# A change to a kernel

A Trainium2 kernel in raw Bass. Each change is traced through the code before it is run; then its result is given, and at the end why.

## The inputs

From the reference program:

~~~python
kernel_name = 'mk_perceiver_d2_seqx_r4_3369b1'
~~~

The reference program's inputs, by name, type and shape:

~~~text
x: float32 [2, 256, 256]
ctx_768: float32 [2, 4096, 192]
L0_xattn_Wq: float32 [256, 1024]
L0_xattn_Wk: float32 [192, 1024]
L0_xattn_Wv: float32 [192, 1024]
L0_xattn_Wo: float32 [1024, 256]
L0_xattn_bo: float32 [256]
L0_xattn_q_down: float32 [256, 32]
L0_xattn_q_up: float32 [32, 1024]
L0_xattn_q_alpha: float32 [1]
L0_xattn_k_down: float32 [192, 32]
L0_xattn_k_up: float32 [32, 1024]
L0_xattn_k_alpha: float32 [1]
L0_xattn_v_down: float32 [192, 32]
L0_xattn_v_up: float32 [32, 1024]
L0_xattn_v_alpha: float32 [1]
L0_xattn_o_down: float32 [1024, 32]
L0_xattn_o_up: float32 [32, 256]
L0_xattn_o_alpha: float32 [1]
L0_xattn_Wk_ipa: float32 [192, 1024]
L0_xattn_Wv_ipa: float32 [192, 1024]
L0_attn_W_in: float32 [1288, 256]
L0_attn_b_in: float32 [1288]
L0_attn_conv_w: float32 [768, 4]
L0_attn_conv_b: float32 [768]
L0_attn_dt_bias: float32 [8]
L0_attn_A_log: float32 [8]
L0_attn_D: float32 [8]
L0_attn_norm_w: float32 [512]
L0_attn_W_out: float32 [256, 512]
L0_attn_b_out: float32 [256]
L0_ffn_gate_w: float32 [8, 256]
L0_ffn_w_gate: float32 [8, 128, 256]
L0_ffn_w_up: float32 [8, 128, 256]
L0_ffn_w_down: float32 [8, 256, 128]
L1_xattn_Wq: float32 [256, 256]
L1_xattn_bq: float32 [256]
L1_xattn_Wk: float32 [192, 256]
L1_xattn_bk: float32 [256]
L1_xattn_Wv: float32 [192, 256]
L1_xattn_bv: float32 [256]
L1_xattn_Wo: float32 [256, 256]
L1_xattn_bo: float32 [256]
L1_xattn_ln_gamma: float32 [256]
L1_xattn_ln_beta: float32 [256]
L1_attn_w_q: float32 [256, 256]
L1_attn_w_k: float32 [256, 256]
L1_attn_w_v: float32 [256, 256]
L1_attn_w_o: float32 [256, 256]
L1_ffn_gate_w: float32 [8, 256]
L1_ffn_beta: float32 [8]
L1_ffn_gate_proj_w: float32 [8, 256, 512]
L1_ffn_up_proj_w: float32 [8, 256, 512]
L1_ffn_down_proj_w: float32 [8, 512, 256]
L1_ffn_shared_gate_w: float32 [1, 256, 512]
L1_ffn_shared_up_w: float32 [1, 256, 512]
L1_ffn_shared_down_w: float32 [1, 512, 256]
~~~

## The kernel

This version passes the check below. Parts that the changes do not touch are left out, as marked.

~~~python
from contextlib import ExitStack
import numpy as np
import concourse.bass as bass
from concourse import mybir
from concourse.alu_op_type import AluOpType as ALU
F32 = mybir.dt.float32
F32R = mybir.dt.float32r
U32 = mybir.dt.uint32
ACT = mybir.ActivationFunctionType
AX = mybir.AxisListType.X
P = 128
B = 2
L = 256
D = 256
T = B * L
TT = T // P
# ... lines 17 to 23 left out
class Core:
    def __init__(self, nc, ctx, args):
# ... lines 26 to 28 left out
        self.ident = self.sbuf(ctx, "ident", [P, P])
        self.ones = self.sbuf(ctx, "ones", [P, P])
        self.psum = ctx.enter_context(nc.psum_tensor("psum_banks", [P, 8, BANK], F32))
    def sbuf(self, ctx, name, shape, dtype=F32, side=None):
        return ctx.enter_context(self.nc.sbuf_tensor(self.unused(name), shape, dtype, side=side or "left"))
    def sem(self, ctx, name, lasting=False):
        semaphore = (self.program if lasting else ctx).enter_context(self.nc.semaphore(self.unused(name)))
        if not lasting:
            assert semaphore.num not in self.counted, "a semaphore that hasn't been cleared since its last use"
            self.counted.add(semaphore.num)
        return semaphore
    def clear_semaphores(self):
# ... lines 41 to 43 left out
        with self.nc.Block() as block:
            @block.gpsimd
            def _(pool):
                for first, last in zip(firsts, lasts):
# ... lines 48 to 54 left out
def setup(core, meanwhile):
    nc = core.nc
    with ExitStack() as ctx:
        x_in = core.sem(ctx, "x_in")
        zeroed = core.sem(ctx, "zeroed")
        with nc.Block() as block:
# ... lines 61 to 67 left out
            def _(pool):
                pool.memset(core.ident[:, :], 0.0).then_inc(zeroed, 1)
                pool.memset(core.ones[:, :], 1.0)
                pool.wait_ge(zeroed, 1)
                pool.affine_select(out=core.ident[:, :], in_=core.ident[:, :], compare_op=ALU.not_equal, fill=1.0,
                                   base=0, pattern=[[-1, P]], channel_multiplier=1)
def layernorm_transposed(core, xnT, tag, meanwhile=None):
    nc, psum = core.nc, core.psum
    with ExitStack() as ctx:
# ... lines 77 to 88 left out
        with nc.Block() as block:
# ... lines 90 to 116 left out
            def _(pe):
                for t in range(TT):
                    pe.wait_ge(xn_ready, t + 1)
                    for c in range(DC):
                        last = pe.transpose(psum[:, c, t * P:(t + 1) * P], xn[:, t, c * P:(c + 1) * P],
                                            core.ident[:, :])
# ... lines 123 to 159 left out
def l0_weights(core, w_parts, s, wk, wv, parts_stored):
    nc, psum = core.nc, core.psum
    wq, raw, up, down, alpha = s.wq, s.raw, s.up, s.down, s.alpha
    with ExitStack() as ctx:
# ... lines 164 to 173 left out
        with nc.Block() as block:
# ... lines 175 to 180 left out
            def _(pe):
                for semaphore, count in s.loads:
                    pe.wait_ge(semaphore, count)
                for i in range(6):
                    last = pe.transpose(psum[0:RANK, i // 4, i % 4 * P:(i % 4 + 1) * P], down[:, i, :], core.ident[:, :])
# ... lines 186 to 224 left out
def l0_queries(core, wq, xnT, qT, last, tokens):
    nc, psum = core.nc, core.psum
    with ExitStack() as ctx:
        q_done = core.sem(ctx, "q_done")
        q_kept = core.sem(ctx, "q_kept")
        with nc.Block() as block:
            @block.sync
            def _(sp):
                for dst, src in last.pairs:
                    sp.dma_start(dst, src).then_inc(last.arrived, 16)
                for step in range(tokens.SLOTS):
                    tokens.start(sp, step)
# ... lines 237 to 272 left out
def l0_last_weights_and_context(core, last, qT, p_ipaT, parts_stored, first_w, tokens, started, cA_hi, cA_lo, cB):
    nc, psum = core.nc, core.psum
    HK = H0 * IPA
    G, SLOTS, STEPS_C = tokens.G, tokens.SLOTS, tokens.STEPS
    tok, wA, wB = last.tok, last.wA, last.wB
    with ExitStack() as ctx:
# ... lines 279 to 284 left out
        top = core.sbuf(ctx, "s_ipa_max", [P, TT * H0])
# ... lines 286 to 303 left out
        with nc.Block() as block:
            @block.sync
            def _(sp):
# ... lines 307 to 310 left out
                for i in range(started, STEPS_C):
                    if i >= SLOTS:
                        sp.wait_ge(turned, i - SLOTS + 1)
                    tokens.start(sp, i)
# ... lines 315 to 318 left out
            def _(pe):
                def turn(i):
                    pe.wait_ge(tokens.arrived[i % SLOTS], 32 * (i // SLOTS + 1))
# ... lines 322 to 324 left out
                    turn_tokens(pe, core, 2 * (i % 2), tokens.tok[:, i % SLOTS, :, :]).then_inc(turned, 1)
                pe.wait_ge(last.arrived, 16 * len(last.pairs))
                pe.transpose(psum[:, 4, 0:B * IPA], tok[:, 0:P], core.ident[0:B * IPA, 0:B * IPA])
                pe.transpose(psum[0:CB, 4, B * IPA:2 * B * IPA], tok[:, P:CD],
                             core.ident[0:B * IPA, 0:B * IPA]).then_inc(tok_turned, 1)
                turn(0)
# ... lines 331 to 337 left out
                turn(1)
                pe.wait_ge(k_ready, 4)
                for b in range(B):
# ... lines 341 to 344 left out
                    turn(2 + b)
                for t in range(TT):
                    pe.wait_ge(sT_kept, t // 2 + 1)
                    done = pe.transpose(psum[:, 4, t * HK:(t + 1) * HK], sT[:, t * P:(t + 1) * P], core.ident[0:HK, 0:HK])
                done.then_inc(s_done, 1)
                for i in range(4, STEPS_C - 1):
                    turn(i)
                pe.wait_ge(soft, 5)
                for t in range(TT):
                    done = pe.transpose(psum[0:HK, 5, t * P:(t + 1) * P],
                                        e[:, t * H0:(t + 1) * H0, :].rearrange("p h k -> p (h k)"), core.ident[:, :])
                done.then_inc(p_turned, 1)
                turn(STEPS_C - 1)
            @block.vector
            def _(dve):
# ... lines 360 to 389 left out
                dve.tensor_reduce(top[:, :], sp, AX, ALU.max).then_inc(soft, 1)
                dve.wait_ge(soft, 1)
                dve.tensor_tensor(s[:, :, :], sp, top[:, :, None].to_broadcast([P, TT * H0, IPA]),
# ... lines 393 to 444 left out
def turn_tokens(pe, core, bank, tok):
    for g in range(4):
        for w in range(2):
            last = pe.transpose(core.psum[:, bank + w, g * P:(g + 1) * P], tok[:, g, w * P:(w + 1) * P], core.ident[:, :])
# ... lines 449 to 454 left out
        self.core, self.b = core, b
# ... lines 456 to 458 left out
        rows = slice(step * self.G * P, (step + 1) * self.G * P)
# ... lines 460 to 462 left out
FIRST_STEP = -1
LAST_STEP = UNITS * STEPS
# ... lines 465 to 478 left out
def steps_of_pieces():
    first, second, top, behind = ({g: [] for g in range(FIRST_STEP, LAST_STEP)} for _ in range(4))
    for m in range(1, UNITS):
        for c in range(CHUNKS):
            if (m, c) != (1, 0):
                second[key_step(m, c)].append(("keys", m, c))
            for i in range(2):
                top[max_step(m, c, i)].append(("max", m, c, i))
# ... lines 487 to 493 left out
    return first, second, top, behind
# ... lines 495 to 500 left out
def l0_attention(core, keep, late, first_w, cA_hi, cA_lo, cB, qT, p_ipaT):
# ... lines 502 to 507 left out
    first, second, top, behind = steps_of_pieces()
    in_bank0 = [("keys", 1, 0)] + [p for g in range(FIRST_STEP, LAST_STEP) for p in first[g] + second[g] + behind[g]]
    before_in_bank0 = dict(zip(in_bank0, [("keys", 0, CHUNKS - 2)] + in_bank0))
    wide = nc.dram_tensor("ctx_second_wide", (N, 2 * P), F32, kind="Internal").ap()
    with ExitStack() as ctx:
# ... lines 513 to 518 left out
        neg_max = core.sbuf(ctx, "neg_max", [P, 4])
# ... lines 520 to 525 left out
        sem = lambda n: core.sem(ctx, n)
# ... lines 527 to 570 left out
        with nc.Block() as block:
# ... lines 572 to 669 left out
            def _(dve):
# ... lines 671 to 705 left out
                def maxima(m):
                    dve.wait_ge(m_read, (m + 1) * CHUNKS * 2)
                    dve.tensor_reduce(neg_max[:, :], part_max[:, :, :, :].rearrange("p h t c -> p (h t) c"), AX,
# ... lines 709 to 768 left out
                for g in range(FIRST_STEP, LAST_STEP):
# ... lines 770 to 774 left out
                    for piece in top[g][:1] + second[g] + top[g][1:] if maximum_first(g) else second[g] + top[g]:
# ... lines 776 to 797 left out
            def _(pe):
# ... lines 799 to 806 left out
                def prepare(piece, alone=False):
# ... lines 808 to 849 left out
                    if kind in ("turn_a", "turn_b"):
                        c, part = piece[2], cA_lo if kind == "turn_a" else cB
                        pe.wait_ge(tok_in[c % 4], (c // 4 + 1) * 32)
                        for g in range(CHUNK // P):
                            tile = slice(c * CHUNK + g * P, c * CHUNK + (g + 1) * P)
                            last = pe.transpose(psum[:, bank, g * P:(g + 1) * P], part[:, tile].bitcast(F32), core.ident[:, :])
                        last.then_inc(turned, 1)
                def spread_maxima(m):
                    pe.wait_ge(max_ready, m + 1)
                    for i in range(2):
                        for h in range(2):
                            at = 2 * h + i
                            last = pe.matmul(psum[rows(h), 1, i * P:(i + 1) * P], neg_max[:, at:at + 1].to_broadcast([P, HD0]),
                                             core.ident[:, :], start=True, stop=True, tile_position=(0, HD0 * h))
# ... lines 864 to 918 left out
                def output_part(step):
                    ident = core.ident
                    if 1 <= step <= 8:
                        pe.wait_ge(o_kept, step)
                    if step in (0, 1):
                        if step == 0:
                            pe.wait_ge(wo_in, 16 * len(o.wo_pairs))
                        for i in range(4):
                            last = pe.transpose(psum[0:RANK, 0, i * P:(i + 1) * P], o.down[:, 4 * step + i, :], ident[:, :])
# ... lines 928 to 933 left out
                    if step == 6:
                        pe.wait_ge(ipa_in, 16 * len(o.ipa_pairs))
                        pe.transpose(psum[:, 0, 0:B * IPA], o.tok[:, 0:P], ident[0:B * IPA, 0:B * IPA])
                        pe.transpose(psum[0:CB, 0, B * IPA:2 * B * IPA], o.tok[:, P:CD],
                                     ident[0:B * IPA, 0:B * IPA]).then_inc(o_turned, 1)
# ... lines 939 to 972 left out
                for g in range(FIRST_STEP, LAST_STEP):
# ... lines 974 to 988 left out
                    for piece in top[g][:1]:
# ... lines 990 to 992 left out
                    for piece in top[g][1:]:
# ... lines 994 to 1002 left out
def l0_cross_attention(core, keep):
# ... lines 1004 to 1006 left out
    with ExitStack() as attention, ExitStack() as late:
# ... lines 1008 to 1011 left out
        with ExitStack() as early:
# ... lines 1013 to 1017 left out
            tokens = ContextLoads(core, early, 0)
# ... lines 1019 to 1022 left out
            l0_queries(core, w_qkv.wq, xnT, qT, last, tokens)
            l0_last_weights_and_context(core, last, qT, p_ipaT, parts_stored, first_w, tokens, tokens.SLOTS, cA_hi, cA_lo, cB)
# ... lines 1025 to 1034 left out
def turned_weights(core, items, tag, loads):
    nc, psum = core.nc, core.psum
    with ExitStack() as ctx:
        turned = core.sem(ctx, tag + "_w_turned")
        kept = [core.sem(ctx, f"{tag}_w_kept{i}") for i in range(2)]
        with nc.Block() as block:
            @block.tensor
            def _(pe):
                for semaphore, count in loads:
                    pe.wait_ge(semaphore, count)
                for i, (src, dst) in enumerate(items):
# ... lines 1046 to 1048 left out
                    pe.transpose(psum[0:cols, i % 8, 0:rows], src, core.ident[0:rows, 0:rows]).then_inc(turned, 1)
            @block.scalar
            def _(act):
                for i, (src, dst) in enumerate(items):
# ... lines 1053 to 1057 left out
            def _(dve):
                for i, (src, dst) in enumerate(items):
# ... lines 1060 to 1063 left out
def start_loads(core, ctx, pairs, tag):
# ... lines 1065 to 1078 left out
    return [(semaphore, 16 * len(lot)) for semaphore, lot in zip(arrived, lots)]
# ... lines 1080 to 1173 left out
def ssm_scan(core, s):
    nc, psum = core.nc, core.psum
    UNITS = B * SH
    with ExitStack() as ctx:
# ... lines 1178 to 1197 left out
        with nc.Block() as block:
# ... lines 1199 to 1213 left out
            def _(pe):
# ... lines 1215 to 1220 left out
                for t in range(TT):
                    if t >= 2:
                        pe.wait_ge(x_ready, t - 1)
                    for c in range(XT):
                        last = pe.transpose(psum[:, 2 + t % 2, c * P:(c + 1) * P], s.xbc[:, c, t * P:(t + 1) * P],
                                            core.ident[:, :])
# ... lines 1227 to 1387 left out
def l0_state_space(core, s):
    with ExitStack() as ctx:
# ... lines 1390 to 1398 left out
        items = [(s.w_in[:, t, c * P:(c + 1) * P], s.w_inT[:, c, t * P:(t + 1) * P])
                 for t in range(full) for c in range(DC)]
        items += [(s.w_in[0:SH, full, c * P:(c + 1) * P], s.w_inT[:, c, full * P:DPROJ]) for c in range(DC)]
        items += [(s.w_out[:, r, c * P:(c + 1) * P], s.w_outT[:, c, r * P:(r + 1) * P])
                  for r in range(DC) for c in range(XT)]
        turned_weights(core, items, "ssm", s.loads)
# ... lines 1405 to 1409 left out
def route(core, xnT, gate_w, beta, top, weight, tag):
    nc, psum = core.nc, core.psum
    with ExitStack() as ctx:
# ... lines 1413 to 1420 left out
        index_f = core.sbuf(ctx, tag + "_index_f", [P, TT, top])
        e = core.sbuf(ctx, tag + "_exp_logit", [P, TT, EX])
        sigmoid = core.sbuf(ctx, tag + "_sigmoid", [P, TT, EX])
        chosen = core.sbuf(ctx, tag + "_chosen", [P, top, TT, EX])
# ... lines 1425 to 1436 left out
        with nc.Block() as block:
# ... lines 1438 to 1447 left out
            def _(pe):
                pe.wait_ge(gate_in, loads)
                for c in range(DC):
                    last = pe.transpose(psum[:, 0, c * EX:(c + 1) * EX], gate[:, c * P:(c + 1) * P],
                                        core.ident[0:EX, 0:EX])
# ... lines 1453 to 1464 left out
            def _(dve):
# ... lines 1466 to 1488 left out
                dve.tensor_copy(index_f[:, :, :], index[:, :, 0:top]).then_inc(index_ready, 1)
# ... lines 1490 to 1494 left out
                for k in range(top):
                    for t in range(TT):
                        out = weight[:, t, :] if top == 1 else chosen[:, k, t, :]
                        dve.scalar_tensor_tensor(out, number[:, :], index_f[:, t, k:k + 1], sigmoid[:, t, :],
                                                 ALU.is_equal, ALU.mult).then_inc(picked, 1)
                if top == 2:
                    dve.wait_ge(picked, top * TT)
# ... lines 1502 to 1512 left out
def l0_mixture(core, s):
    nc, psum, a = core.nc, core.psum, core.args
    with ExitStack() as ctx:
# ... lines 1516 to 1519 left out
        items = []
        for e in range(EX):
            items += [(s.raw[:, k, e, c * P:(c + 1) * P], gate_upT[:, e, k, c, :]) for k in range(2) for c in range(DC)]
            items += [(s.raw_down[:, e, c, :], downT[:, e, c * P:(c + 1) * P]) for c in range(DC)]
        turned_weights(core, items, "moe0", s.loads)
        layernorm_transposed(core, xnT, "moe0")
        route(core, xnT, a["L0_ffn_gate_w"], None, 1, weight, "moe0")
        with ExitStack() as late:
# ... lines 1528 to 1540 left out
            with nc.Block() as block:
                @block.tensor
                def _(pe):
                    for t in range(TT):
                        last = pe.transpose(psum[0:EX, 0, t * P:(t + 1) * P], weight[:, t, :], core.ident[:, :])
                    last.then_inc(turned, 1)
                    pe.wait_ge(weightT_ready, 1)
                    def spread_weight(e):
                        if e >= 1:
                            pe.wait_ge(xs_ready, e)
                        pe.matmul(psum[:, 1, :], core.ident[0:EX, e:e + 1].to_broadcast([EX, P]), weightT[:, :],
# ... lines 1552 to 1614 left out
def fetch_expert(s, engine, slot, sources, at):
    for dst, src, k in zip((s.w_gu[:, slot, 0], s.w_gu[:, slot, 1], s.wd[:, slot]), sources, (DC, DC, MT)):
# ... lines 1617 to 1777 left out
H1, HD1 = 16, 16
GROUP = 4
GROUPS = H1 // GROUP
GD = GROUP * HD1
VW = HD1 + 1
HEAD_PAIRS = H1 // 2
SCALE1 = HD1 ** -0.5
NORM_EPS = 1e-12
def l1x_queries(core, s):
    nc, psum = core.nc, core.psum
    with ExitStack() as ctx:
# ... lines 1789 to 1795 left out
        q_hi = core.sbuf(ctx, "q1_normed_hi", [P, TT, H1, HD1], F32R)
        qn = core.sbuf(ctx, "q1_parts", [P, TT, H1, 4, HD1])
# ... lines 1798 to 1806 left out
        with nc.Block() as block:
            @block.tensor
            def _(pe):
# ... lines 1810 to 1814 left out
                for t in range(TT):
                    pe.wait_ge(qn_ready, 2 * t + 2)
                    for pair in range(HEAD_PAIRS):
                        last = pe.transpose(psum[:, pair, t * P:(t + 1) * P],
                                            qn[:, t, 2 * pair:2 * pair + 2, :, :].rearrange("p h a d -> p (h a d)"),
                                            core.ident[:, :])
# ... lines 1821 to 1825 left out
            def _(dve):
# ... lines 1827 to 1836 left out
                for t in range(TT):
                    dve.tensor_scalar(q_hi[:, t, :, :], s.Qp[:, t, :].rearrange("p (h d) -> p h d", d=HD1),
                                      norm[:, t:t + 1], None, ALU.mult).then_inc(q_hi_ready, 1)
                for t in range(TT):
                    dve.wait_ge(q_hi_ready, t + 1)
                    dve.tensor_copy(qn[:, t, :, 0:2, :],
                                    q_hi[:, t, :, None, :].bitcast(F32).to_broadcast([P, H1, 2, HD1])).then_inc(qn_ready, 1)
                    dve.scalar_tensor_tensor(qn[:, t, :, 2, :], s.Qp[:, t, :].rearrange("p (h d) -> p h d", d=HD1),
# ... lines 1845 to 1847 left out
                for pair in range(0, HEAD_PAIRS, 2):
                    dve.tensor_copy(s.q_parts[:, pair, :], psum[:, pair, :])
            @block.scalar
            def _(act):
# ... lines 1852 to 1857 left out
                for pair in range(1, HEAD_PAIRS, 2):
# ... lines 1859 to 1890 left out
def l1x_keys_values(core, b, s, keys, values, inv_norm, k_ready):
    nc, psum = core.nc, core.psum
    G = 4
    with ExitStack() as ctx:
# ... lines 1895 to 1900 left out
        sem = lambda n: core.sem(ctx, n)
# ... lines 1902 to 1915 left out
        with nc.Block() as block:
            @block.gpsimd
            def _(pool):
                pool.memset(values[:, :, :, :, HD1], 1.0)
# ... lines 1920 to 1938 left out
            def _(pe):
                passes = ((0, cA_hi), (1, cA_hi), (0, cA_lo), (2, cB), (3, cB))
                def turn(c, slot, i):
# ... lines 1942 to 1972 left out
                def chunk(c, slot, after, first=False):
                    project_keys(c, slot)
                    if after:
                        turn(c + 1, *after)
# ... lines 1977 to 1980 left out
                turn(0, 0, 0)
# ... lines 1982 to 1990 left out
            def _(act):
# ... lines 1992 to 1997 left out
                def keys_hi(c, d):
                    act.wait_ge(k_done, c * 2 + d + 1)
                    for half in range(2):
                        rows = slice(GD * half, GD * (half + 1))
# ... lines 2002 to 2023 left out
            def _(dve):
# ... lines 2025 to 2034 left out
                def keys_lo(c, d):
                    for half in range(2):
                        rows, other = slice(GD * half, GD * (half + 1)), slice(GD * (1 - half), GD * (2 - half))
# ... lines 2038 to 2042 left out
                def keep_values(c):
                    for half in range(2):
                        dve.wait_ge(v_done, c * 2 + half + 1)
                        for j in range(2):
                            last = dve.tensor_tensor(
                                values[:, :, bass.ds(c * G + 2 * half + j, 1), :, 0:HD1].rearrange("p g a h d -> p (g a) h d"),
                                psum[:, 4 + half, j * D:(j + 1) * D].rearrange("p (g h d) -> p g h d", h=GROUP, d=HD1),
                                s.bv[:, :].rearrange("p (g h d) -> p g h d", h=GROUP, d=HD1), ALU.add)
# ... lines 2051 to 2077 left out
def load_key_pairs(sp, s, keys, g, half, k_ready):
    cols = slice(half * HT * P, (half + 1) * HT * P)
    for r in range(GROUP):
        hi, lo = GD * (g % 2) + HD1 * r, GD * (1 - g % 2) + HD1 * r
        for i, row in enumerate((hi, lo, hi)):
            to = GD * (r % 2) + HD1 * i
            sp.dma_start(s.k_pairs[to:to + HD1, half, r // 2, :].bitcast(F32),
                         keys[row:row + HD1, g, cols].bitcast(F32)).then_inc(k_ready[half], 16)
def l1x_attention(core, b, s, keys, inv_norm, k_ready):
# ... lines 2087 to 2089 left out
    with ExitStack() as ctx:
        probs = core.sbuf(ctx, "probs1", [P, 4, GROUP, L])
        sem = lambda n: core.sem(ctx, n)
# ... lines 2093 to 2096 left out
        with nc.Block() as block:
# ... lines 2098 to 2118 left out
            def _(pe):
                def scores(step):
# ... lines 2121 to 2126 left out
                    for pair in range(2):
                        for h in range(2):
                            rows = slice(GD * h, GD * (h + 1))
# ... lines 2130 to 2150 left out
def l1x_output(core, s):
    nc, psum = core.nc, core.psum
    with ExitStack() as ctx:
        inv = core.sbuf(ctx, "o1_inv", [P, TT, H1])
# ... lines 2155 to 2162 left out
        sem = lambda n: core.sem(ctx, n)
# ... lines 2164 to 2166 left out
        with nc.Block() as block:
# ... lines 2168 to 2175 left out
            def _(pe):
                for t in range(TT):
                    for g in range(GROUPS):
                        last = pe.transpose(psum[:, t, g * P:(g + 1) * P], s.o_raw[:, g, t * P:(t + 1) * P], core.ident[:, :])
                    last.then_inc(turned, 1)
                for t in range(TT):
                    pe.wait_ge(o_ready, t + 1)
                    for c in range(DC):
                        last = pe.transpose(psum[:, 4 + c, t * P:(t + 1) * P], o[:, t, c * P:(c + 1) * P], core.ident[:, :])
# ... lines 2185 to 2191 left out
            def _(dve):
                for t in range(TT):
                    dve.wait_ge(turned, t + 1)
                    got = psum[:, t, :].rearrange("p (h w) -> p h w", w=32)
                    dve.reciprocal(inv[:, t, :], got[:, :, HD1]).then_inc(o_step, 1)
                    dve.wait_ge(o_step, t + 1)
                    dve.tensor_tensor(o[:, t, :].rearrange("p (h d) -> p h d", d=HD1), got[:, :, 0:HD1],
                                      inv[:, t, :, None].to_broadcast([P, H1, HD1]), ALU.mult).then_inc(o_ready, 1)
# ... lines 2200 to 2230 left out
def l1_cross_attention(core, ctx):
    s = Tiles()
    s.Qp = core.sbuf(ctx, "Qp", [P, TT, D])
    s.q_parts = core.sbuf(ctx, "q1_parts_turned", [P, HEAD_PAIRS, T], F32R)
# ... lines 2235 to 2261 left out
def fetch_l1_self_attention(core, ctx):
    a, s = core.args, Tiles()
    s.cos = core.sbuf(ctx, "rope_cos_t", [P, 2, HD1])
    s.sin = core.sbuf(ctx, "rope_sin_t", [P, 2, HD1])
# ... lines 2266 to 2272 left out
def l1_self_attention(core, s):
    nc, psum = core.nc, core.psum
    with ExitStack() as ctx:
# ... lines 2276 to 2279 left out
        items = []
        for i in range(4):
            for r in range(DC):
                for c in range(DC):
                    dst = woT[:, c, r * P:(r + 1) * P] if i == 3 else qkvT[:, c, i * D + r * P:i * D + (r + 1) * P]
                    items.append((s.raw[:, i, r, c * P:(c + 1) * P], dst))
        turned_weights(core, items, "self", s.loads)
        layernorm_transposed(core, xnT, "self")
        v_flat = core.sbuf(ctx, "v_self", [P, TT * H1 * VW + 16])
        v = v_flat[:, 0:TT * H1 * VW].rearrange("p (t h d) -> p t h d", t=TT, h=H1)
        turned_parts = core.sbuf(ctx, "qk_self_parts_turned", [P, 2, HEAD_PAIRS, T], F32R)
        with ExitStack() as mid:
            qk = core.sbuf(mid, "qk_rotated", [P, TT, 2 * D])
            qk_sin = core.sbuf(mid, "qk_sin", [P, TT, 2 * D])
            qk_hi = core.sbuf(mid, "qk_self_hi", [P, TT, 2 * H1, HD1], F32R)
            parts = core.sbuf(mid, "qk_self_parts", [P, TT, 2, H1, 4, HD1])
# ... lines 2296 to 2299 left out
            rounds = [(side, first) for first in (0, HEAD_PAIRS // 2) for side in range(2)]
            def turned_bank(r, i):
                return 4 * (1 - r % 2) + i
            def turned_to(r, i):
                side, first = rounds[r]
                return turned_parts[:, side, first + i, :]
            with nc.Block() as block:
                @block.gpsimd
                def _(pool):
                    pool.memset(parts[:, :, 0, :, 3, :], 0.0)
                    pool.memset(parts[:, :, 1, :, 3, 1:HD1], 0.0)
                    pool.memset(parts[:, :, 1, :, 3, 0:1], 1.0).then_inc(padded, 1)
                    pool.memset(v[:, :, :, HD1], 1.0)
                    pool.memset(v_flat[:, TT * H1 * VW:], 0.0)
# ... lines 2314 to 2317 left out
                def _(pe):
                    for t in range(TT):
                        if t >= 2:
                            pe.wait_ge(rotated, 3 * (t - 1))
                            pe.wait_ge(v_kept, t - 1)
                        for c in range(DC):
                            last = pe.matmul(psum[:, t % 2, :], xnT[:, c, t * P:(t + 1) * P], qkvT[:, c, 0:2 * D], start=c == 0, stop=c == DC - 1)
                        last.then_inc(qk_done, 1)
                        for c in range(DC):
                            last = pe.matmul(psum[:, 2 + t % 2, 0:D], xnT[:, c, t * P:(t + 1) * P], qkvT[:, c, 2 * D:3 * D], start=c == 0, stop=c == DC - 1)
                        last.then_inc(v_done, 1)
                    pe.wait_ge(padded, 1)
                    for r, (side, first) in enumerate(rounds):
                        if r == 1:
                            pe.wait_ge(rotated, 3 * TT)
                            pe.wait_ge(v_kept, TT)
                        if r >= 2:
                            pe.wait_ge(kept[0], 2 * (r - 1))
                            pe.wait_ge(kept[1], 2 * (r - 1))
                        for t in range(TT):
                            if r == 0:
                                pe.wait_ge(hi_spread, 2 * (t + 1))
                                pe.wait_ge(lo_ready, 2 * (t + 1))
                            for i in range(HEAD_PAIRS // 2):
                                last = pe.transpose(psum[:, turned_bank(r, i), t * P:(t + 1) * P],
                                                    parts[:, t, side, 2 * (first + i):2 * (first + i) + 2, :, :].rearrange("p h a d -> p (h a d)"),
                                                    core.ident[:, :])
                        last.then_inc(turned, 1)
                @block.scalar
                def _(act):
                    def spread_hi(t):
                        act.wait_ge(hi_ready, t + 1)
                        act.activation(parts[:, t, 0, :, 0:2, :], qk_hi[:, t, 0:H1, None, :].bitcast(F32).to_broadcast([P, H1, 2, HD1]),
                                       ACT.Copy).then_inc(hi_spread, 1)
                        k_slots = parts[:, t, 1, :, :, :].rearrange("p h (s two) d -> p h s two d", two=2)[:, :, :, 0, :]
                        act.activation(k_slots, qk_hi[:, t, H1:2 * H1, None, :].bitcast(F32).to_broadcast([P, H1, 2, HD1]),
                                       ACT.Copy).then_inc(hi_spread, 1)
                    for t in range(TT):
                        act.wait_ge(v_done, t + 1)
                        act.activation(v[:, t, :, 0:HD1], psum[:, 2 + t % 2, 0:D].rearrange("p (h d) -> p h d", d=HD1),
                                       ACT.Copy).then_inc(v_kept, 1)
                        if t >= 1:
                            spread_hi(t - 1)
                    spread_hi(TT - 1)
                    for r in range(len(rounds)):
                        act.wait_ge(turned, r + 1)
                        for i in range(2):
                            act.activation(turned_to(r, i), psum[:, turned_bank(r, i), :], ACT.Copy).then_inc(kept[0], 1)
                @block.vector
                def _(dve):
                    def rotate(t):
                        dve.wait_ge(qk_done, t + 1)
                        got = psum[:, t % 2, :].rearrange("p (h d) -> p h d", d=HD1)
                        pairs = psum[:, t % 2, :].rearrange("p (h d two) -> p h d two", d=HD1 // 2, two=2)
                        out = qk_sin[:, t, :].rearrange("p (h d two) -> p h d two", d=HD1 // 2, two=2)
                        signed = sin[:, t % 2, :].rearrange("p (d two) -> p d two", two=2)
                        dve.tensor_tensor(qk[:, t, :].rearrange("p (h d) -> p h d", d=HD1), got,
                                          cos[:, t % 2, None, :].to_broadcast([P, 2 * H1, HD1]), ALU.mult).then_inc(rotated, 1)
                        for part in range(2):
                            dve.tensor_tensor(out[:, :, :, part], pairs[:, :, :, 1 - part],
                                              signed[:, None, :, part].to_broadcast([P, 2 * H1, HD1 // 2]),
                                              ALU.mult).then_inc(rotated, 1)
                    def split(t):
                        whole = qk[:, t, :].rearrange("p (h d) -> p h d", d=HD1)
                        dve.wait_ge(summed, t + 1)
                        dve.tensor_copy(qk_hi[:, t, :, :], whole).then_inc(hi_ready, 1)
                        dve.wait_ge(hi_ready, t + 1)
                        for side, slot in ((0, 2), (1, 1)):
                            heads = slice(side * H1, (side + 1) * H1)
                            dve.tensor_tensor(parts[:, t, side, :, slot, :], whole[:, heads, :], qk_hi[:, t, heads, :].bitcast(F32),
                                              ALU.subtract).then_inc(lo_ready, 1)
                    for t in range(TT):
                        rotate(t)
                        if t >= 1:
                            split(t - 1)
                    split(TT - 1)
                    for r in range(len(rounds)):
                        dve.wait_ge(turned, r + 1)
                        for i in range(2, 4):
                            dve.tensor_copy(turned_to(r, i), psum[:, turned_bank(r, i), :]).then_inc(kept[1], 1)
# ... lines 2398 to 2410 stand in the diff
        o = core.sbuf(ctx, "self_o", [P, TT, D])
        oT = core.sbuf(ctx, "self_oT", [P, DC, T])
        sem = lambda n: core.sem(ctx, n)
        s_done, max_ready, neg_ready, p_ready, pv_done, kept, inv_ready, o_ready, back, o_turned, oT_ready, y_done = (
            sem("self_" + n) for n in ("scores_done", "max_ready", "neg_ready", "probs_ready", "pv_done", "o_kept",
                                       "inv_ready", "o_ready", "o_back", "o_turned", "oT_ready", "y_done"))
        neg_in = sem("self_neg_max_in")
        ready = {"top": max_ready, "turn": neg_ready, "exp": p_ready}
        SLOTS = 3
        def bank_of(i):
            return 2 + 2 * (i % SLOTS)
        with nc.Block() as block:
            @block.sync
            def _(sp):
# ... lines 2425 to 2435 stand in the diff
                    item, bank = items[i], bank_of(i)
                    if i >= SLOTS:
                        other = items[i - SLOTS]
                        pe.wait_ge(ready[other[0]], count[other])
                    if item[0] == "turn":
                        b = item[1]
# ... lines 2442 to 2453 stand in the diff
                            for h in range(2):
                                rows = slice(GD * h, GD * (h + 1))
                                last = pe.matmul(psum[:, bank + h, pair * L:(pair + 1) * L], turned_parts[rows, still, 2 * g + pair, tile],
                                                 turned_parts[rows, moving, 2 * g + pair, whole], start=True, stop=True)
                    last.then_inc(s_done, 1)
                def weigh(item):
                    _, b, g, k = item
                    n = count[item] - 1
                    group = b * GROUPS + g
                    pe.wait_ge(p_ready, n + 1)
                    if k == 0 and group >= 2:
                        pe.wait_ge(kept, group - 1)
                    for r in range(GROUP):
                        at = ((b * QT + k) * H1 + g * GROUP + r) * VW
                        last = pe.matmul(psum[32 * r:32 * r + 32, group % 2, 0:L], v_flat[:, at:at + 32],
                                         probs[:, n % 4, r % 2 * 2 + r // 2, :], start=k == 0, stop=k == QT - 1,
                                         tile_position=(0, 32 * r))
                    last.then_inc(pv_done, 1)
                scores(0)
                scores(1)
                for i, item in enumerate(items):
                    if i + 2 < len(items):
                        scores(i + 2)
                    if item[0] == "exp":
                        weigh(item)
                pe.wait_ge(kept, B * GROUPS)
                for t in range(TT):
                    for g in range(GROUPS):
                        last = pe.transpose(psum[:, t, g * P:(g + 1) * P], o_raw[:, g, t * P:(t + 1) * P], core.ident[:, :])
                    last.then_inc(back, 1)
                for t in range(TT):
                    pe.wait_ge(o_ready, t + 1)
                    for c in range(DC):
                        last = pe.transpose(psum[:, 6 + c, t * P:(t + 1) * P], o[:, t, c * P:(c + 1) * P], core.ident[:, :])
                last.then_inc(o_turned, 1)
                pe.wait_ge(oT_ready, DC)
                for t in range(TT):
                    for c in range(DC):
                        last = pe.matmul(psum[:, t, 0:D], oT[:, c, t * P:(t + 1) * P], woT[:, c, :], start=c == 0, stop=c == DC - 1)
                    last.then_inc(y_done, 1)
            @block.scalar
            def _(act):
                for i, item in enumerate(items):
                    bank = bank_of(i)
                    if item[0] == "exp":
                        n = count[item] - 1
                        act.wait_ge(s_done, i + 1)
                        if n >= 4:
                            act.wait_ge(pv_done, n - 3)
                        act.activation(probs[:, n % 4, :, :], psum[:, bank:bank + 2, :].rearrange("p t (a q) -> p (t a) q", q=L),
                                       ACT.Exp, scale=SCALE1).then_inc(p_ready, 1)
                    if item[0] == "turn":
                        b = item[1]
                        act.wait_ge(s_done, i + 1)
                        act.activation(neg_turned[:, b * L:(b + 1) * L], psum[0:H1, bank, 0:L], ACT.Copy).then_inc(neg_ready, 1)
            @block.vector
            def _(dve):
                def keep(item):
                    _, b, g, k = item
                    if k == QT - 1:
                        dve.wait_ge(pv_done, count[item])
                        dve.tensor_copy(o_raw[:, g, b * L:(b + 1) * L], psum[:, (b * GROUPS + g) % 2, 0:L]).then_inc(kept, 1)
                for i, item in enumerate(items):
                    bank = bank_of(i)
# ... lines 2518 to 2524 stand in the diff
                        keep(items[i - 3])
                for item in items[-3:]:
                    keep(item)
                for t in range(TT):
                    dve.wait_ge(back, t + 1)
                    got = psum[:, t, :].rearrange("p (h w) -> p h w", w=32)
                    dve.reciprocal(inv[:, t, :], got[:, :, HD1]).then_inc(inv_ready, 1)
                    dve.wait_ge(inv_ready, t + 1)
                    dve.tensor_tensor(o[:, t, :].rearrange("p (h d) -> p h d", d=HD1), got[:, :, 0:HD1],
                                      inv[:, t, :, None].to_broadcast([P, H1, HD1]), ALU.mult).then_inc(o_ready, 1)
                dve.wait_ge(o_turned, 1)
                for c in range(DC):
                    dve.tensor_copy(oT[:, c, :], psum[:, 6 + c, :]).then_inc(oT_ready, 1)
                for t in range(TT):
                    dve.wait_ge(y_done, t + 1)
                    dve.tensor_tensor(core.x[:, t, :], core.x[:, t, :], psum[:, t, 0:D], ALU.add)
def store(core, out):
    nc = core.nc
    with ExitStack() as ctx:
        stored = core.sem(ctx, "stored")
        with nc.Block() as block:
            @block.sync
            def _(sp):
                sp.dma_start(out.rearrange("b (t p) d -> p (b t) d", p=P), core.x[:, :, :]).then_inc(stored, 16)
                sp.wait_ge(stored, 16)
def perceiver(nc, args, out):
    with ExitStack() as ctx:
        core = Core(nc, ctx, args)
        with ExitStack() as layer:
            w_state_space, w_mixture = l0_cross_attention(core, layer)
            core.clear_semaphores()
            l0_state_space(core, w_state_space)
            core.clear_semaphores()
            l0_mixture(core, w_mixture)
            core.clear_semaphores()
        with ExitStack() as layer:
            w_self, w_mixture = l1_cross_attention(core, layer)
            core.clear_semaphores()
            l1_self_attention(core, w_self)
            core.clear_semaphores()
            l1_mixture(core, w_mixture)
        store(core, out)
def rope_tables():
    rates = np.power(10000.0, np.arange(8) / 8.0).astype(np.float32)
    angle = (np.arange(L, dtype=np.float32)[:, None] * rates[None, :]).astype(np.float64)
    cos, sin = np.cos(angle).astype(np.float32), np.sin(angle).astype(np.float32)
    return np.repeat(cos, 2, 1), np.stack([-sin, sin], -1).reshape(L, 16)
def kernel(**inputs):
    import concourse.bacc as bacc
    from concourse.bass_utils import run_bass_kernel_spmd
    nc = bacc.Bacc("TRN2", target_bir_lowering=False, num_devices=1)
    cos, sin = rope_tables()
    arrays, args = {}, {}
    for name, value in {**inputs, "rope_cos": cos, "rope_sin": sin}.items():
        value = np.ascontiguousarray(value)
        arrays["in_" + name] = value
        args[name] = nc.dram_tensor("in_" + name, value.shape, mybir.dt.from_np(value.dtype), kind="ExternalInput").ap()
    out = nc.dram_tensor("out", (B, L, D), F32, kind="ExternalOutput").ap()
    perceiver(nc, args, out)
    result = run_bass_kernel_spmd(nc, [arrays], core_ids=[0])
    return result.results[0]["out"]
~~~

## The check

Each version is built for the chip and then run in the instruction-level simulator with its race detector on. The run must end, and the outputs must be finite and agree with the reference within bounds. A version can fail by a data race, a semaphore race, a deadlock, NaN or inf, wrong values, a read of memory that it has not written, or a refusal by the build. The simulator fills memory that was never written with NaN and refuses most reads of bytes that still belong to an earlier tile. The race detector takes semaphore waits and drains, with what follows from them, as order. Queue order serves between TensorE's matmuls and transposes, except in the row-tile case below; on another engine it does not order a compute instruction's write after an earlier compute instruction's read, whatever the distance. It also counts as data races, when nothing orders them, two engines on one PSUM bank and 32-partition quadrant, reads included; two matmuls from different row tiles of one tiling mode into one bank and quadrant; and two Pool instructions in which different Q7 cores both read or both write the same 16 partitions, the cores being counted from each operand's start partition. A wait on an engine's compute instruction covers its earlier compute instructions. Most reads of SBUF or PSUM bytes last written under another tensor's name are refused, padding included.

## Change 1, to the kernel above

~~~diff
--- before.py
+++ after.py
@@ -2398,13 +2398,10 @@
         QT = L // P
         tops = [[("top", b, t, g) for t in range(QT) for g in range(GROUPS)] for b in range(B)]
         exps = [[("exp", b, g, k) for g in range(GROUPS) for k in range(QT)] for b in range(B)]
-        items = tops[0] + [("turn", 0)] + tops[1][:3]
-        for e, top in zip(exps[0], tops[1][3:]):
-            items += [e, top]
-        items += [("turn", 1)] + exps[0][len(tops[1]) - 3:] + exps[1]
+        items = tops[0] + [("turn", 0)] + tops[1] + [("turn", 1)] + exps[0] + exps[1]
         count = {item: sum(other[0] == item[0] for other in items[:i + 1]) for i, item in enumerate(items)}
         probs = core.sbuf(ctx, "self_probs", [P, 4, GROUP, L])
-        neg_max = core.sbuf(ctx, "self_neg_max", [P, TT, 2, HEAD_PAIRS])
+        neg_max = core.sbuf(ctx, "self_neg_max", [P, TT, HEAD_PAIRS, 2])
         neg_turned = core.sbuf(ctx, "self_neg_max_turned", [H1, T], F32R)
         o_raw = core.sbuf(ctx, "self_o_raw", [P, GROUPS, T])
         inv = core.sbuf(ctx, "self_inv", [P, TT, H1])
@@ -2425,11 +2422,9 @@
                 for b in range(B):
                     tokens = slice(b * L, (b + 1) * L)
                     sp.wait_ge(neg_ready, b + 1)
-                    for h in range(2):
-                        row = GD * h + 3 * HD1
-                        for j in range(HEAD_PAIRS):
-                            sp.dma_start(turned_parts[row:row + 1, 0, j, tokens].bitcast(F32),
-                                         neg_turned[h * HEAD_PAIRS + j:h * HEAD_PAIRS + j + 1, tokens].bitcast(F32)).then_inc(neg_in, 16)
+                    for j in range(HEAD_PAIRS):
+                        rows = turned_parts[3 * HD1:3 * HD1 + GD + 1:GD, 0, j, tokens]
+                        sp.dma_start(rows.bitcast(F32), neg_turned[2 * j:2 * j + 2, tokens].bitcast(F32)).then_inc(neg_in, 16)
             @block.tensor
             def _(pe):
                 def scores(i):
@@ -2442,12 +2437,12 @@
                         pe.wait_ge(max_ready, (b + 1) * len(tops[0]))
                         for t in range(QT):
                             last = pe.transpose(psum[0:H1, bank, t * P:(t + 1) * P],
-                                                neg_max[:, b * QT + t, :, :].rearrange("p h j -> p (h j)"), core.ident[:, :])
+                                                neg_max[:, b * QT + t, :, :].rearrange("p j h -> p (j h)"), core.ident[:, :])
                     else:
                         kind, b, x, y = item
                         g, at = (y, x) if kind == "top" else (x, y)
                         if kind == "exp":
-                            pe.wait_ge(neg_in, 16 * H1 * (b + 1))
+                            pe.wait_ge(neg_in, 16 * HEAD_PAIRS * (b + 1))
                         tile, whole = slice(b * L + at * P, b * L + (at + 1) * P), slice(b * L, (b + 1) * L)
                         still, moving = (0, 1) if kind == "top" else (1, 0)
                         for pair in range(2):
@@ -2518,7 +2513,7 @@
                     if item[0] == "top":
                         _, b, t, g = item
                         dve.wait_ge(s_done, i + 1)
-                        dve.tensor_reduce(neg_max[:, b * QT + t, :, 2 * g:2 * g + 2],
+                        dve.tensor_reduce(neg_max[:, b * QT + t, 2 * g:2 * g + 2, :].rearrange("p j h -> p h j"),
                                           psum[:, bank:bank + 2, :].rearrange("p h (a k) -> p h a k", k=L), AX, ALU.max,
                                           negate=True).then_inc(max_ready, 1)
                     if i >= 3 and items[i - 3][0] == "exp":
~~~

### Trace

1. The hunks in order.
 - `items` becomes tops[0], turn 0, tops[1], turn 1, exps[0], exps[1]. This touches the score banks 2 to 7 and the counts of `max_ready`, `neg_ready`, `p_ready` and `neg_in`.
 - `neg_max` changes from [P, TT, 2, 8] to [P, TT, 8, 2].
 - SP now issues one DMA per head pair into two rows of `turned_parts`, with 16 on `neg_in` each.
 - The transpose in the turn flattens (j h).
 - The exp wait becomes `16 * HEAD_PAIRS * (b + 1)`.
 - The `tensor_reduce` output is a rearranged view of `neg_max`.

2. Sizes: QT = 2, GROUPS = 4, so each `tops[b]` and `exps[b]` has 8 items. Indices 0-7 are tops[0], 8 is turn 0, 9-16 are tops[1], 17 is turn 1, 18-25 are exps[0] and 26-33 are exps[1]. The total is 34, the same set of items. `neg_max` keeps its byte size.

3. Does the new layout pair each value with the right head? For group g, the reduce reads `psum[:, bank:bank + 2, :]` as [p, h, a], with a the pair and 2g + a = j. It writes `neg_max[..., 2g:2g+2, :]` viewed as p h j, so element (j, h) sits at 2j + h. All 16 columns are filled by four groups before the turn, which waits on `max_ready` 8 or 16. The transpose puts head pair j, half h on partition 2j + h. The output is SBUF fp32 with free-dimension strides 1 and 2, a plain access pattern for VectorE. The mapping closes here.

4. Does the DMA reach the right rows? `3 * HD1` = 48 and the stop is 48 + 64 + 1 = 113 with step 64, giving rows 48 and 112. Those are the old `GD * h + 3 * HD1` for h = 0, 1. The source is rows 2j and 2j+1, so row 48 gets h = 0 and row 112 gets h = 1. Both sides are [2, 256]. The partition step is in dim 0, which is where the Trainium skill's DMA page says the partition is taken from. j runs 0 to 7, so each b covers 16 rows' worth of data in 8 DMAs. No fault in the addresses.

5. Can the new order block PE? `scores(i)` waits for item i-3.
 - scores(8), called in the trip i = 6, waits on max_ready for item 5 and then on 8; tops 0-7 are already issued.
 - scores(11) waits on neg_ready 1, from ACT's copy of turn 0.
 - scores(17) waits on max_ready 16; item 16 was issued a trip earlier.
 - scores(20) waits on neg_ready 2.
 - scores(21) waits on p_ready 1, with exp 18 already issued in the trip i = 16.

 VectorE has no keep before i = 21, and by then all tops are done. `weigh` of group 2 waits on kept 1, which follows pv_done 2. ACT's exp n = 4 waits on pv_done 1. The chain moves forward to item 33, and the last three keeps run after the loop. No cycle.

6. Score bank reuse: `bank_of` gives 2, 4, 6 in turn. Items 17, 18, 19 have i%3 = 2, 0, 1, so banks 6, 2, 4. Item 20 returns to bank 6 after neg_ready 2, which follows ACT's read of the turn. Item 18 in bank 2 waits for the reduce of item 15 through `max_ready`. The reads are finished before each overwrite, so no bank conflict enters.

7. Do the DMA writes collide with matmul reads of `turned_parts`? Batch 0's columns are read by tops[0], which finish before turn 0's `s_done`, then ACT, then `neg_ready` 1, then SP. Batch 1's columns are read by tops[1], before turn 1 in the same way. Top reads of batch 1 and DMA writes of batch 0 use disjoint columns. Write-after-read closes on those chains.

8. Does the wait on `neg_in` identify batch 0's DMAs? The quoted lines are `sp.wait_ge(neg_ready, b + 1)`, then 8 times `.then_inc(neg_in, 16)`, and on PE `pe.wait_ge(neg_in, 16 * HEAD_PAIRS * (b + 1))`. The totals are 128 after batch 0 and 256 after batch 1. The counts agree with the DMA number: 16 * 8 = 128.

9. What holds batch 1's DMAs back while PE waits for 128? In the old order the first exp came before turn 1, so PE passed the batch 0 wait (then 256) before issuing the turn that leads to `neg_ready` 2. In the new order turn 1 is index 17 and the first exp is index 18.
 - PE issues turn 1 in the trip i = 15. The waits it has made by then are on max_ready and neg_ready 1, none on `neg_in`.
 - ACT copies turn 1 after s_done 18 and raises neg_ready to 2. ACT never waits on `neg_in`.
 - SP has issued batch 0's 8 DMAs without waiting for completion. It passes neg_ready 2 and issues batch 1's 8 DMAs onto the same semaphore.
 - PE in the trip i = 16 calls scores(18) and waits for neg_in >= 128.

 Nothing orders completion of batch 0's DMAs before the batch 1 issue, nor PE's wait before it.

10. Would one issuing queue supply the order? The Trainium skill's DMA page says completion is not FIFO per issuing engine, and that two DMAs in flight sharing one semaphore can let a wait pass early because a later DMA's engine completions fill the count. Here seven batch 0 DMAs (112) plus 16 from batch 1 can reach 128 with row 48 or 112 of one pair not landed. The two-row shape uses few engines, but that does not make 128 mean that batch 0's eight DMAs have landed.

11. Is the second wait sound? neg_in >= 256 at item 26 needs all 16 DMAs, so it can only be met by all of them. Only the 128 wait is ambiguous. A consequence is that exp 18 could read a row of `turned_parts` not yet written by its DMA, which is a data hazard behind the same ambiguous wait.

12. Weighing: layout, rows, counts, banks and progress all close. What remains is the wait for 128 on `neg_in`, which increments of both batches can meet, since turn 1 now precedes it. The missing order is in the program on every schedule, and the semaphore is its first object; the unordered read of the rows follows from it. The forecast is a semaphore race on `neg_in`, with a data race on `turned_parts` as the next possibility.

Verdict before the run: it fails with a semaphore race (chance of passing: 8 in 100).

### Result

The version failed with a semaphore race.

~~~text
SemaphoreRace: SP (I-20479) increments semaphore 205:self_neg_max_in from 128 to 144 and is not ordered after PE (I-20576)'s wait for it >= 128, which can be met by SP (I-20470) (incremented it to 16), SP (I-20471) (incremented it to 32), SP (I-20472) (incremented it to 48), SP (I-20473) (incremented it to 64), SP (I-20474) (incremented it to 80), SP (I-20475) (incremented it to 96), SP (I-20476) (incremented it to 112), SP (I-20477) (incremented it to 128) and also by SP (I-20471) (incremented it to 32), SP (I-20472) (incremented it to 48), SP (I-20473) (incremented it to 64), SP (I-20474) (incremented it to 80), SP (I-20475) (incremented it to 96), SP (I-20476) (incremented it to 112), SP (I-20477) (incremented it to 128) and this update: on hardware the wait may pass after either.
~~~

## Trying a fix

Step 9 found it: the increment from 128 to 144 on `self_neg_max_in` is the first landing after batch 0's eight, and batch 1's DMAs are ordered after neither PE's wait for 128 nor those eight. SP must see 128 before issuing batch 1.

~~~diff
--- before.py
+++ after.py
@@ -2423,4 +2423,6 @@
                     tokens = slice(b * L, (b + 1) * L)
                     sp.wait_ge(neg_ready, b + 1)
+                    if b >= 1:
+                        sp.wait_ge(neg_in, 16 * HEAD_PAIRS * b)
                     for j in range(HEAD_PAIRS):
                         rows = turned_parts[3 * HD1:3 * HD1 + GD + 1:GD, 0, j, tokens]
~~~

With the wait, only batch 0's eight DMAs can reach 128, and every batch 1 increment follows all the increments that PE's wait counts. SP then waits only on DMAs already issued, so no cycle arises, and no semaphore or space is added. The remaining risk is a second fault hidden so far, perhaps in the stepped two-row DMA or the head layout; rows and mapping recount correctly, so that weighs little. Chance of passing: 92 in 100.

The patched version passed the check.

The pass confirms that this wait removes the reported race, and no later fault shows; it was not run on a chip. The patch cures the fault: batch 1's increments now follow the eight that PE's 128 counts. It gives up the overlap of the two batches' DMAs. "SP must see 128 before issuing batch 1" is too strong: a semaphore for each batch would serve too.

## Why change 1 failed

For a wait for at least a count that only DMAs raise, an increment that it did not count is safe only when ordered after the wait or after the increments that it counted; the rule is the check's, and batch 1's had neither order. Before the change, `16 * H1` had to be reached before PE issued turn 1, without which SP could not start batch 1. A chip is exposed too (not run): item 18 could read a stale maximum row.

The trace in hindsight. The forecast was right, and steps 9 and 10 decided it. Step 10 left "few engines" open: by the DMA page that it names, two-row patterns would give k = 2 if carried as written, so 14 of each 16 come at once. Ten issued DMAs would then already give 140 (not run). The possible data race on `turned_parts` (steps 11 and 12) shared the cause, and the patched version passes without it. That version keeps the new order, layout and two-row DMAs.

To carry over. When work is reordered so that a later batch's DMAs can be issued before the consumer's wait for the earlier batch, check whether both batches increment one semaphore and, if so, whether the later increments are ordered after those that the wait counts. A correct total does not show which DMAs reached it.
